# A change to a kernel

A Trainium2 kernel in raw Bass. Each change is traced through the code before it is run; then its result is given, and at the end why.

## The inputs

The reference program's inputs, by name, type and shape:

~~~text
x: float32 [8, 256, 256]
ctx_1024: float32 [8, 256, 256]
mask_BxS2_if1: int32 [8, 256]
mask_Bx1xS2_ik0: int32 [8, 1, 256]
g_xattn: float32 [4]
g_ffn: float32 [4]
L0_xattn_Wq: float32 [256, 256]
L0_xattn_Wk: float32 [256, 256]
L0_xattn_Wv: float32 [256, 256]
L0_xattn_Wcq: float32 [256, 256]
L0_xattn_Wck: float32 [256, 256]
L0_xattn_Wcv: float32 [256, 256]
L0_xattn_gamma: float32 [256]
L0_xattn_beta: float32 [256]
L0_xattn_W1: float32 [256, 256]
L0_xattn_b1: float32 [256]
L0_ffn_router_W: float32 [256, 15]
L0_ffn_router_b: float32 [15]
L0_ffn_sW1: float32 [256, 256]
L0_ffn_sb1: float32 [256]
L0_ffn_sW2: float32 [256, 256]
L0_ffn_sb2: float32 [256]
L0_ffn_eW1: float32 [15, 256, 256]
L0_ffn_eb1: float32 [15, 256]
L0_ffn_eW2: float32 [15, 256, 256]
L0_ffn_eb2: float32 [15, 256]
L1_xattn_Wq: float32 [256, 256]
L1_xattn_bq: float32 [256]
L1_xattn_Wk: float32 [256, 256]
L1_xattn_bk: float32 [256]
L1_xattn_Wv: float32 [256, 256]
L1_xattn_bv: float32 [256]
L1_xattn_Wo: float32 [256, 256]
L1_xattn_bo: float32 [256]
L1_ffn_gate_w: float32 [8, 256]
L1_ffn_expert_gate: float32 [8, 704, 256]
L1_ffn_expert_up: float32 [8, 704, 256]
L1_ffn_expert_down: float32 [8, 256, 704]
L1_ffn_shared_gate: float32 [704, 256]
L1_ffn_shared_up: float32 [704, 256]
L1_ffn_shared_down: float32 [256, 704]
L2_xattn_Wq: float32 [256, 256]
L2_xattn_bq: float32 [256]
L2_xattn_Wk: float32 [256, 256]
L2_xattn_bk: float32 [256]
L2_xattn_Wv: float32 [256, 256]
L2_xattn_bv: float32 [256]
L2_xattn_Wo: float32 [256, 256]
L2_xattn_bo: float32 [256]
L2_ffn_ln_gamma: float32 [256]
L2_ffn_ln_beta: float32 [256]
L2_ffn_Wr: float32 [8, 256]
L2_ffn_W12: float32 [8, 2048, 256]
L2_ffn_W3: float32 [8, 256, 1024]
L3_xattn_ln_gamma: float32 [256]
L3_xattn_ln_beta: float32 [256]
L3_xattn_w_q: float32 [256, 1024]
L3_xattn_w_kv: float32 [256, 2048]
L3_xattn_w_out: float32 [1024, 256]
L3_xattn_b_out: float32 [256]
L3_xattn_gate: float32 [1]
L3_ffn_shared_up: float32 [1, 256, 1024]
L3_ffn_shared_down: float32 [1, 1024, 256]
L3_ffn_routed_up: float32 [8, 256, 1024]
L3_ffn_routed_down: float32 [8, 1024, 256]
L3_ffn_router_w: float32 [256, 8]
~~~

## The kernel

This version passes the check below. Parts that the changes do not touch are left out, as marked.

~~~python
from contextlib import ExitStack
import numpy as np
import concourse.bass as bass
from concourse import mybir
from concourse.alu_op_type import AluOpType as ALU
F32 = mybir.dt.float32
F32R = mybir.dt.float32r
BF16 = mybir.dt.bfloat16
I32 = mybir.dt.int32
ACT = mybir.ActivationFunctionType
AX = mybir.AxisListType
P = 128
B = 8
S = 256
D = 256
N = B * S
T = N // P
KC = D // P
TB = S // P
BS = 128
XROWS = 64 * BS
BIG = 3.0e38
# ... lines 23 to 58 left out
        v.tensor_scalar(dst[:, t, :], src[:, t, :], st["mv"][:, t, 0:1], st["rstd"][:, t:t + 1],
                        ALU.subtract, ALU.mult)
# ... lines 61 to 65 left out
class Alloc:
# ... lines 67 to 77 left out
    def sem(self, name):
        self.sems.append(self.nc.alloc_semaphore(f"{self.name}_{name}"))
        return self.sems[-1]
def result_rows(E, K):
    return (N * K + E * (BS - 1)) // BS * BS
def moe_phase(nc, G, name, layer, E, K, FC, CG, R, NS, NRAW, EARLY, PER, glu, func, shared, w_dram, rw_dram, rb_dram=None,
# ... lines 84 to 97 left out
    UW = (2 if glu else 1) * HC
    CW = KC * UW + CG * D
# ... lines 100 to 105 left out
    NGA = 4 if LATE and glu else 8
# ... lines 107 to 114 left out
    x, ident = G["x"], G["ident"]
    tg = G["tanh_g"][:, 4 + layer:5 + layer]
    with ExitStack() as ctx:
        M = Alloc(nc, ctx, name)
        sb, ps, sem = M.sb, M.ps, M.sem
# ... lines 120 to 123 left out
        p_k, slot_r = G["p_k"], G["slot_r"]
# ... lines 125 to 135 left out
        bn, mv = (early("bn", [P, T, 6]), early("mv", [P, T, 2])) if layer == 0 else (None, G["mv"])
# ... lines 137 to 139 left out
        nT = [early(f"nT{q}", [P, KC, P]) for q in range(2)]
# ... lines 141 to 161 left out
        if LATE:
            gath = [sb(f"gath{q}", [P, K, D]) for q in range(NGA)]
        else:
            gath = [whi[:, :, :].rearrange("p r c -> p (r c)")[:, K * D * q:K * D * (q + 1)].bitcast(F32).rearrange("p (k d) -> p k d", k=K)
# ... lines 166 to 172 left out
        loaded, var_ready, rstd_ready, stats, n_ready, nt_turned, nT_ready, lg_ready = (sem(s) for s in (
# ... lines 174 to 203 left out
        def up_cols(g, k):
            at = g * CW + k * UW
            return slice(at, at + UW)
        def down_cols(g, c):
            at = g * CW + KC * UW + c * D
# ... lines 209 to 214 left out
        with nc.Block() as block:
# ... lines 216 to 250 left out
            def _(pool):
                def split_piece(u):
                    src, hi_, lo_ = pieces[u]
                    cols = raw[u % NRAW][:, 0:src.shape[1]]
# ... lines 255 to 275 left out
                if LATE:
                    at, q = loads[-1]
# ... lines 278 to 515 left out
            def _(v):
                def bc_e(a):
                    return a[:, :].rearrange("p (t o) -> p t o", o=1).broadcast_to([P, T, E])
                def moments(g):
                    if layer == 0:
                        for t in range(8 * g, 8 * g + 8):
                            v.bn_stats(bn[:, t, :], x[:, t, :])
                        v.drain()
                        for t in range(8 * g, 8 * g + 8):
                            v.bn_aggr(mv[:, t, :], bn[:, t, :])
                        v.drain()
                    r8 = slice(8 * g, 8 * g + 8)
                    v.tensor_scalar(tmp[:, r8], mv[:, r8, 1], 1e-5, None, ALU.add).then_inc(var_ready, 1)
# ... lines 529 to 836 left out
def setup_phase(nc, G, I):
    with ExitStack() as ctx:
        A = Alloc(nc, ctx, "set")
        loaded = A.sem("loaded")
        before = A.sb("before", [P, P])
# ... lines 842 to 863 left out
    G = {
        "x": A.sb("x", [P, T, D]),
        "ident": A.sb("ident", [P, P]),
        "identr": A.sb("identr", [P, P], F32R),
        "before_bf": A.sb("before_bf", [P, P], BF16),
        "ones_bf": A.sb("ones_bf", [P, P], BF16),
# ... lines 870 to 872 left out
        "p_k": [A.sb(f"p_{k}", [P, T]) for k in range(3)],
        "slot_r": A.sb("slot_r", [P, T, 3], I32),
        "tanh_g": A.sb("tanh_g", [P, 8]),
        "mv": A.sb("mv", [P, T, 2]),
# ... lines 877 to 881 left out
def moe_layer(nc, G, I, layer, jobs=(), out=None):
# ... lines 883 to 937 left out
def load_split(nc, name, jobs, st_cols, loads=None, vector_first=None, scalar_first=None, pool_work=None):
    with ExitStack() as ctx:
        A = Alloc(nc, ctx, name)
# ... lines 941 to 984 left out
def wide_phase(nc, G, I, name, layer, K, rows, weights, w, inner, gate):
# ... lines 986 to 999 left out
    with ExitStack() as ctx:
        A = Alloc(nc, ctx, name)
        sb, ps, sem = A.sb, A.ps, A.sem
        hl = lambda n, shape: [sb(f"{n}_{h}", shape, F32R) for h in ("hi", "lo")]
        x, ident = G["x"], G["ident"]
        wq, wk, wv, wo = (w[n] for n in ("q", "k", "v", "o"))
        seen = sb("seen", [P, TB])
        tg, bo, gb, gate_sb = sb("tg", [P, 1]), sb("bo", [P, D]), sb("gb", [P, 2, D]), sb("gate", [P, 1])
        bn, mv = sb("bn", [P, T, 6]), sb("mv", [P, T, 2])
        root, root2, var, minus_half = (sb(n, [P, T]) for n in ("root", "root2", "var", "minus_half"))
        gath = sb("gath", [P, TB, K, D])
        QT, KT = hl("QT", [P, H, S]), hl("KT", [P, 8, S])
        V = hl("V", [P, TB, HD])
        n_sb = sb("n", [P, TB, D])
        nT, cT = hl("nT", [P, KC, S]), hl("cT", [P, KC, S])
# ... lines 1015 to 1022 left out
        loaded, tg_ready, cleared, c_in = (sem(n) for n in ("loaded", "tg_ready", "cleared", "c_in"))
        rows_in, rows_used, mv_ready, root_ready, biased, bo_ready = (
            sem(n) for n in ("rows_in", "rows_used", "mv_ready", "root_ready", "biased", "bo_ready"))
        s_ready, m_ready, e_done, r_done, n_done, t_ready, ph_done, pl_done, pv_done, oh_done, ol_done, out_ready = (
            sem(n) for n in ("s_ready", "m_ready", "e_done", "r_done", "n_done", "t_ready", "ph_done", "pl_done", "pv_done",
                             "oh_done", "ol_done", "out_ready"))
        n_ready, rd_ready, rd_hi, rd_done = (sem(n) for n in ("n_ready", "rd_ready", "rd_hi", "rd_done"))
        CUTS = [1, B - 1]
        PIECES = [*range(K), "stats", "means"]
        TAKE = dict(zip((*range(10 - 2 * (K - 1), 12, 2), 12, 13), PIECES))
# ... lines 1033 to 1045 left out
        def bc_t(a, n):
            return a.rearrange("p (o n) -> p o n", o=1).broadcast_to([P, TB, n])
        with nc.Block() as block:
            @block.sync
            def _(sp):
                def load_c(i, lo, nxt):
                    b = i + nxt
                    srcs = [G["ctxT"][h][b] if isinstance(b, int) else
                            G["ctxT"][h][bass.ds(sp.snap(b), 1)].rearrange("o p k s -> (o p) k s") for h in range(2)]
                    if not (isinstance(i, int) and i + nxt == 0):
                        wait_own(sp, rd_ready, i, lo, nxt - 1, "V1", 1, False)
                    for h in range(2):
                        sp.dma_start(cT[h][:, :, :].bitcast(F32), srcs[h]).then_inc(c_in, 16)
# ... lines 1059 to 1160 left out
            def _(act):
# ... lines 1162 to 1180 left out
                def round_(i, lo, turn, a, pos, kind, part):
                    bank = r_ps[pos % 2]
                    both = bank[:, :].rearrange("p (c s) -> p c s", c=2)
# ... lines 1184 to 1224 left out
            def _(v):
                def take_rows(b, piece):
                    tiles = range(TB * b, TB * b + TB)
                    if piece == 0:
                        v.wait_ge(rows_in, 16 * TB * K * (b + 1))
                    v.drain()
                    if piece == "stats":
                        for t in tiles:
                            ins = v.bn_stats(bn[:, t, :], x[:, t, :])
                    elif piece == "means":
                        for t in tiles:
                            ins = v.bn_aggr(mv[:, t, :], bn[:, t, :])
                        ins.then_inc(mv_ready, 1)
                    else:
                        for t in tiles:
                            ins = v.scalar_tensor_tensor(x[:, t, :], gath[:, t % TB, piece, :], G["p_k"][piece][:, t:t + 1], x[:, t, :], ALU.mult, ALU.add)
                        if piece == K - 1:
                            ins.then_inc(rows_used, 1)
# ... lines 1243 to 1267 left out
                def moments(b):
                    tiles = range(TB * b, TB * b + TB)
                    v.drain()
                    for t in tiles:
                        v.bn_stats(bn[:, t, :], x[:, t, :])
                    v.drain()
                    for t in tiles:
                        v.bn_aggr(G["mv"][:, t, :], bn[:, t, :])
                def residual(b, t, src):
                    if t == 0:
                        v.wait_ge(biased, b + 1)
                    xt = x[:, TB * b + t, :]
                    return v.scalar_tensor_tensor(xt, src, tg[:, 0:1], xt, ALU.mult, ALU.add)
                def round_(i, lo, a, pos, kind, part):
                    bank = r_ps[pos % 2]
                    both = bank[:, :].rearrange("p (c s) -> p c s", c=2)
# ... lines 1284 to 1289 left out
                    elif kind == "nT":
                        v.tensor_tensor(nT[1][:, part, :], bank[:, 0:S], nT[0][:, part, :].bitcast(F32), ALU.subtract).then_inc(rd_done, 1)
# ... lines 1292 to 1297 left out
                    elif kind == "kT":
                        v.tensor_tensor(KT[1][:, 2 * part:2 * part + 2, :], both, KT[0][:, 2 * part:2 * part + 2, :].bitcast(F32), ALU.subtract).then_inc(rd_done, 1)
                    else:
                        half = 512 * (kind == "V1")
                        v.tensor_tensor(V[1][:, part, half:half + 512], bank[:, :], V[0][:, part, half:half + 512].bitcast(F32), ALU.subtract).then_inc(rd_done, 1)
# ... lines 1303 to 1316 left out
                v.tensor_scalar(bo[:, :], bo[:, :], tg[:, :], None, ALU.mult).then_inc(bo_ready, 1)
# ... lines 1318 to 1347 left out
            def _(pool):
                def normalize(s):
                    pool.wait_ge(r_done, s + 1)
                    pool.tensor_tensor(p_sb[s % 4][:, :, :], p_sb[s % 4][:, :, :],
                                       ri[:, s % 4, :].rearrange("p (t o) -> p t o", o=1).broadcast_to([P, TB, S]), ALU.mult).then_inc(n_done, 1)
                def fetch(b, t):
                    if b > 0 and t == 0:
                        pool.wait_ge(rows_used, b)
                    for k in range(K):
                        pool.indirect_dma_start(out=gath[:, t, k, :], out_offset=None, in_=G["rows_y"][0:rows, :],
                                                in_offset=bass.IndirectOffsetOnAxis(ap=G["slot_r"][:, TB * b + t, k:k + 1], axis=0)
                                                ).then_inc(rows_in, 16)
                def roots(b, half):
                    r2 = slice(TB * b, TB * b + TB)
                    if half == 0:
                        pool.wait_ge(mv_ready, b + 1)
# ... lines 1364 to 1378 left out
                def norm(b, piece):
                    if piece == 0 and b == 1:
                        pool.wait_ge(rd_ready, FIRST.index(("nT", 1)) + 1)
                    elif piece == 0:
                        pool.wait_ge(rd_ready, PRO + (b - 2) * NRD + [r[1:] for r in BODY].index(("nT", 1)) + 1)
                    if piece < TB:
                        at = TB * b + piece
                        pool.tensor_scalar(n_sb[:, piece, :], x[:, at, :], mv[:, at, 0:1], root2[:, at:at + 1], ALU.subtract, ALU.mult)
                        pool.drain()
                    elif piece == TB:
                        pool.tensor_tensor(n_sb[:, :, :], n_sb[:, :, :], bc_t(gb[:, 0, :], D), ALU.mult)
                        pool.drain()
                    else:
                        pool.tensor_tensor(n_sb[:, :, :], n_sb[:, :, :], bc_t(gb[:, 1, :], D), ALU.add).then_inc(n_ready, 1)
                def add_bias(b):
                    pool.tensor_tensor(x_of(b), x_of(b), bc_t(bo[:, :], D), ALU.add).then_inc(biased, 1)
# ... lines 1395 to 1399 left out
                pool.drain().then_inc(cleared, 1)
# ... lines 1401 to 1406 left out
                pool.wait_ge(bo_ready, 1)
                for s in range(LEAD - 1):
                    normalize(s)
                for i in range(B):
                    for h in range(H):
# ... lines 1412 to 1416 left out
                        if i == 0 and h in (1, 2):
                            norm(1, 2 * h - 2)
                            norm(1, 2 * h - 1)
# ... lines 1420 to 1424 left out
                        if 0 < i < B - 1 and h in (0, 1):
                            norm(i + 1, 2 * h)
                            norm(i + 1, 2 * h + 1)
                        if h == 10:
                            add_bias(i)
def small_phase(nc, G, I, name, layer, K, rows, weights, w, mask, biases, rotary):
    H, dh, L = 16, 16, 8
    NS = B * H
    scale = 0.25
    NEG = -1.0e9 if rotary else -BIG
    QB = 384 if rotary else 512
    MC = 3 if rotary else 2
# ... lines 1437 to 1460 stand in the diff
        return 2 * b + 1 + ((kind == "k") == (b > 0))
    with ExitStack() as ctx:
        A = Alloc(nc, ctx, name)
        sb, ps, sem = A.sb, A.ps, A.sem
        hl = lambda n, shape: [sb(f"{n}_{h}", shape, F32R) for h in ("hi", "lo")]
        x, ident, identr = G["x"], G["ident"], G["identr"]
        wq, wk, wv, wo = (w[n] for n in ("q", "k", "v", "o"))
# ... lines 1468 to 1474 stand in the diff
        if rotary:
            cs = sb("cs", [P, TB, 3, 8])
            tri_f, tri, ident16 = sb("tri_f", [P, P]), sb("tri", [P, 2, P], BF16), sb("ident16", [P, P], BF16)
            bad, ok16, kq = sb("bad", [P, B, TB]), sb("ok16", [P, B, TB], BF16), sb("kq", [P, B, TB])
            dg, dgc = sb("dg", [P, B, TB, P], BF16), sb("dgc", [P, B, P], BF16)
            ind = sb("ind", [P, B, P])
            r1, r2, r3, r4 = (sb(f"turn{q}", [P, TB, D]) for q in range(4))
        n_sb = sb("n", [P, TB, D])
        nT, cT = hl("nT", [P, KC, S]), hl("cT", [P, KC, S])
        qf, kf = sb("qf", [P, TB, D]), sb("kf", [P, TB, D])
        qs, ks = (sb(n, [P, TB, H, 4, dh], F32R) for n in ("qs", "ks"))
        QT = [sb(f"QT{q}", [P, 2, H // 2, S], F32R) for q in range(2)]
        KT = [sb(f"KT{q}", [P, H // 2, S], F32R) for q in range(2)]
# ... lines 1488 to 1492 left out
        ri = sb("ri", [P, 16])
        o_sb = sb("o", [P, TB, D])
        OT = hl("OT", [P, 2, S])
        s_ps = [ps(f"s{q}", [P, 512]) for q in range(2)]
        t_ps = [ps(f"t{q}", [P, 512]) for q in range(2)]
        o_ps = [ps(f"o{q}", [P, 512]) for q in range(2)]
# ... lines 1499 to 1511 stand in the diff
            return bank[:, :].rearrange("p (c s) -> p c s", c=2)
        def rotate(e, b, kind, a1, a2):
            f = qf if kind == "q" else kf
            half = lambda y, i: y[:, :, :].rearrange("p t (h e d) -> p t h e d", e=2, d=8)[:, :, :, i, :]
            tab = lambda q, n: cs[:, :, q, :].rearrange("p t (o d) -> p t o d", o=1).broadcast_to([P, TB, n, 8])
            e.tensor_tensor(a1[:, :, :].rearrange("p t (h d) -> p t h d", d=8), f[:, :, :].rearrange("p t (h d) -> p t h d", d=8), tab(0, 32), ALU.mult)
# ... lines 1518 to 1521 left out
            if kind == "q":
                e.drain()
                for t in range(TB):
                    ins = e.tensor_scalar(f[:, t, :], f[:, t, :], kq[:, b, t:t + 1], None, ALU.mult)
            return ins
        def done(kind, b, part=0):
            return USED[(kind, b, part)]
        with nc.Block() as block:
            @block.sync
            def _(sp):
                def load_c(b):
                    if b > 0:
                        sp.wait_ge(rd_ready, POS[("v", b - 1, 0)] + 1)
                    for h in range(2):
# ... lines 1536 to 1544 stand in the diff
                            n = 4 * b + part
                            sp.wait_ge(mt_done, n + 1)
                            for e in range(2):
                                sp.dma_start(QT[b % 2][64 * e + 49:64 * e + 50, e, 2 * part:2 * part + 2, :].bitcast(F32),
                                             mT[n % 2][4 * e:4 * e + 4, :].bitcast(F32)).then_inc(row_in, 16)
                        if kind == "v" and b < B - 1:
                            load_c(b + 1)
            @block.tensor
            def _(pe):
                def scores(s):
                    b, h = divmod(s, H)
                    j = h // 4
                    if h % 4 == 0:
                        pe.wait_ge(rd_act, done("qT", b, j))
                        pe.wait_ge(rd_dve, done("kT", b, j))
                    if s == H:
                        pe.wait_ge(cleared, 2)
                    if s >= 2:
                        pe.wait_ge(m_done, s - 1)
                    bank, q, k = s_ps[s % 2], QT[b % 2], KT[b % 2]
                    if rotary:
# ... lines 1566 to 1572 left out
                    mm.then_inc(s_ready, 1)
                def shifted(s):
# ... lines 1575 to 1577 left out
                    if s >= 2:
                        pe.wait_ge(e_done, s - 1)
                    bank, q, k = t_ps[s % 2], QT[b % 2], KT[b % 2]
                    if rotary:
                        if s == 0:
                            pe.wait_ge(dg_done, 1)
# ... lines 1584 to 1590 left out
                    mm.then_inc(st_ready, 1)
                def values(s):
                    b, h = divmod(s, H)
                    g, half = h % 8, s // 8
                    if h == 0:
                        pe.wait_ge(rd_dve, done("v", b))
                    if g == 0 and half >= 2:
                        pe.wait_ge(on_done, half - 1)
# ... lines 1599 to 1604 left out
                    pe.wait_ge(e_done, s + 1)
# ... lines 1606 to 1610 left out
                    for i, (t, c, at) in enumerate(blocks):
                        mm = pe.matmul(out[:, t, g, :], p[:, at:at + P], v[:, c, h, :], start=(not rotary and g == 0 and i == 0),
                                       stop=(i == len(blocks) - 1), skip_group_check=True)
                    mm.then_inc(pv_done, 1)
                def project(bank, src, w_, swap=False):
                    for t in range(TB):
                        at = (1 - t if swap else t) * P
                        for k in range(KC):
                            mm = mm3(pe, bank[:, t * D:(t + 1) * D], [y[:, k, at:at + P] for y in src], [y[:, k, :] for y in w_],
                                     k == 0, k == KC - 1)
                    return mm
                def round_(kind, b, part):
                    pos = POS[(kind, b, part)]
                    bank = r_ps[pos % 2]
                    if pos >= 2:
                        before = ROUNDS[pos - 2][1:]
                        pe.wait_ge(rd_act if before[0] in ON_ACT else rd_dve, USED[before])
                    if kind == "nT":
                        pe.wait_ge(n_ready, b + 1)
                        for k in range(KC):
                            for t in range(TB):
                                mm = pe.transpose(bank[:, k * S + t * P:k * S + (t + 1) * P], n_sb[:, t, k * P:(k + 1) * P], ident[:, :])
                    elif kind == "q":
                        pe.wait_ge(rd_dve, done("nT", b))
                        mm = project(bank, nT, wq)
                    elif kind == "k":
                        pe.wait_ge(c_in, 32 * (b + 1))
                        mm = project(bank, cT, wk)
                    elif kind == "v":
# ... lines 1640 to 1646 stand in the diff
                            for t in range(TB):
                                at = c * S + (1 - t if kind == "qT" else t) * P
                                mm = pe.transpose(bank[:, at:at + P].bitcast(F32R), flat[:, t, (2 * part + c) * P:(2 * part + c + 1) * P], identr[:, :])
                    elif kind == "mt":
                        n = 4 * b + part
                        pe.wait_ge(mq_ready, n + 1)
                        mm = pe.transpose(bank[0:8, 0:P], mm_sb[n % 2][:, :, :, :].rearrange("p e a t -> p (e a t)"), ident[:, :])
                    elif kind == "OT":
                        pe.wait_ge(on_done, 2 * b + part + 1)
                        for t in range(TB):
                            mm = pe.transpose(bank[:, t * P:(t + 1) * P], o_sb[:, t, part * P:(part + 1) * P], ident[:, :])
                    else:
                        pe.wait_ge(rd_dve, done("OT", b, 1))
# ... lines 1660 to 1666 stand in the diff
                        pe.matmul(cnt[:, :, 1], G["ones_bf"][:, :], ok16[:, :, 0], start=False, stop=True, skip_group_check=True).then_inc(counted, 1)
                    if s == -8:
                        pe.wait_ge(cleared, 1)
                        if rotary:
                            pe.wait_ge(tri_ready, 1)
                    if rotary and s == -3:
                        pe.wait_ge(dg_done, 1)
                        for q in range(2):
                            pe.matmul(o_ps[q][:, :], G["ones_bf"][:, :], dgc[:, 4 * q:4 * q + 4, :], start=True, stop=True).then_inc(ind_ready, 1)
# ... lines 1676 to 1684 left out
            def _(act):
                def weights_of(s):
                    act.wait_ge(st_ready, s + 1)
                    if s >= 3:
                        act.wait_ge(pv_done, s - 2)
                    act.activation(p_sb[s % 3][:, :], t_ps[s % 2][:, 0:QB], ACT.Exp).then_inc(e_done, 1)
                def lay_hi(b, kind):
                    f, dst = (qf, qs) if kind == "q" else (kf, ks)
                    act.wait_ge(q_ready if kind == "q" else k_ready, b + 1)
                    if b > 0:
                        act.wait_ge(rd_ready, POS[(kind + "T", b - 1, 3)] + 1)
                    src = f[:, :, :].rearrange("p t (h d) -> p (t h) d", d=dh)
                    flat = dst[:, :, :, :, :].rearrange("p t h g d -> p (t h) g d")
                    src = src.rearrange("p n (o d) -> p n o d", o=1).broadcast_to([P, TB * H, 2, dh])
                    act.activation(flat[:, :, 0:2, :] if kind == "q" else flat[:, :, 0:3:2, :], src, ACT.Copy).then_inc(laid_hi, 1)
                def round_(kind, b, part):
                    pos = POS[(kind, b, part)]
                    bank = r_ps[pos % 2]
                    if kind == "nT":
                        act.wait_ge(rd_ready, pos + 1)
                        act.activation(nT[0][:, :, :], both(bank), ACT.Copy).then_inc(nT_hi, 1)
                    elif kind == "qT":
                        act.wait_ge(rd_ready, pos + 1)
                        if b >= 2:
                            act.wait_ge(st_ready, 16 * (b - 2) + 4 * part + 4)
# ... lines 1710 to 1712 left out
                    elif kind == "mt":
                        n = 4 * b + part
                        act.wait_ge(rd_ready, pos + 1)
# ... lines 1716 to 1718 left out
                        act.drain().then_inc(mt_done, 1)
                        act.drain().then_inc(rd_act, 1)
                    elif kind == "OT":
                        act.wait_ge(rd_ready, pos + 1)
                        act.activation(OT[0][:, part, :], bank[:, 0:S], ACT.Copy).then_inc(OT_hi, 1)
                act.dma_start(mi[:, :], mask).then_inc(masks_in, 16)
                if rotary:
                    act.dma_start(cs[:, :, :, :], I["rotary"]).then_inc(tables_in, 16)
                    act.dma_start(tri_f[:, :], I["causal"][:, 0, 0:P]).then_inc(tables_in, 16)
                act.dma_start(bo[:, :], weights["bo"].rearrange("(a d) -> a d", a=1).broadcast_to([P, D])).then_inc(bo_in, 16)
# ... lines 1729 to 1745 left out
            def _(v):
                def largest(s):
                    b, h = divmod(s, H)
                    n, e, a = s // 4, h % 2, h % 4 // 2
                    v.wait_ge(s_ready, s + 1)
                    if h % 4 == (3 if rotary else 0) and n >= 2:
                        v.wait_ge(rd_ready, POS[("mt", (n - 2) // 4, (n - 2) % 4)] + 1)
                    m = m3 if rotary else mm_sb[n % 2]
                    v.tensor_reduce(m[:, e, a, :], s_ps[s % 2][:, 0:QB].rearrange("p (c k) -> p c k", c=MC), AX.X, ALU.max).then_inc(m_done, 1)
                    if h % 4 == 3:
                        if rotary:
# ... lines 1757 to 1759 left out
                        v.drain().then_inc(mq_ready, 1)
                def lay_lo(b, kind):
                    f, dst = (qf, qs) if kind == "q" else (kf, ks)
                    v.wait_ge(laid_hi, turn_of(b, kind))
                    src = f[:, :, :].rearrange("p t (h d) -> p (t h) d", d=dh)
                    flat = dst[:, :, :, :, :].rearrange("p t h g d -> p (t h) g d")
                    lo, hi = (2, 0) if kind == "q" else (1, 0)
                    v.tensor_tensor(flat[:, :, lo, :], src, flat[:, :, hi, :].bitcast(F32), ALU.subtract).then_inc(laid_lo, 1)
                def normalize(half):
                    b, g = divmod(half, 2)
                    v.wait_ge(pv_done, 8 * half + 8)
                    if half >= 2:
                        v.wait_ge(rd_ready, POS[("OT", b - 1, g)] + 1)
                    o = o_ps[half % 2][:, 0:16 * (dh + 1)].rearrange("p (n c) -> p n c", c=dh + 1)
                    v.reciprocal(ri[:, :], o[:, :, dh])
                    v.drain()
                    out = o_sb[:, :, g * P:(g + 1) * P].rearrange("p t (h d) -> p t h d", d=dh)
# ... lines 1777 to 1802 stand in the diff
                    for t in tiles:
                        v.bn_aggr(G["mv"][:, t, :], bn[:, t, :])
                def round_(kind, b, part):
                    pos = POS[(kind, b, part)]
                    bank = r_ps[pos % 2]
                    if kind == "nT":
                        v.wait_ge(nT_hi, b + 1)
                        v.tensor_tensor(nT[1][:, :, :], both(bank), nT[0][:, :, :].bitcast(F32), ALU.subtract).then_inc(rd_dve, 1)
                    elif kind in ("q", "k"):
                        v.wait_ge(rd_ready, pos + 1)
                        f, j = (qf, 0) if kind == "q" else (kf, 1)
                        if b > 0:
                            v.wait_ge(laid_hi, turn_of(b - 1, kind))
                        v.scalar_tensor_tensor(f[:, :, :], both(bank), scale if kind == "q" else 1.0, bc_t(b3[:, j, :]), ALU.mult, ALU.add)
                        v.drain().then_inc(rd_dve, 1)
                        if rotary and b == 0 and kind == "q":
                            v.wait_ge(kq_done, 1)
                            rotate(v, 0, "q", r3, r4).then_inc(q_ready, 1)
                        elif rotary:
                            v.drain().then_inc(f_raw, 1)
                        else:
                            v.drain().then_inc(q_ready if kind == "q" else k_ready, 1)
                    elif kind == "v":
                        v.wait_ge(rd_ready, pos + 1)
                        if b >= 2:
                            v.wait_ge(pv_done, 16 * (b - 1))
                        heads = lambda a: a.rearrange("p t (h d) -> p t h d", d=dh)
                        v.tensor_tensor(vp[b % 2][:, :, :, 0:dh], heads(both(bank)), heads(bc_t(b3[:, 2, :])), ALU.add).then_inc(rd_dve, 1)
                    elif kind == "kT":
                        v.wait_ge(rd_ready, pos + 1)
                        if b >= 2:
                            v.wait_ge(st_ready, 16 * (b - 2) + 4 * part + 4)
                        v.tensor_copy(KT[b % 2][:, 2 * part:2 * part + 2, :], both(bank)).then_inc(rd_dve, 1)
                    elif kind == "OT":
                        v.wait_ge(OT_hi, 2 * b + part + 1)
# ... lines 1838 to 1850 stand in the diff
                    v.tensor_scalar(flat(bad), mi[:, :], 0.0, None, ALU.is_equal)
# ... lines 1852 to 1858 stand in the diff
                    v.drain().then_inc(kq_done, 1)
# ... lines 1860 to 1866 stand in the diff
                        v.tensor_scalar(flat(kq), flat(kq), 1.0, 0.0, ALU.add, ALU.max)
# ... lines 1868 to 1892 stand in the diff
                    if b > 0:
                        pool.wait_ge(rd_ready, POS[("nT", b - 1, 0)] + 1)
                    r2 = slice(TB * b, TB * b + TB)
                    pool.wait_ge(mv_ready, b + 1)
                    pool.tensor_scalar(var[:, r2], mv[:, r2, 1], 1e-5, None, ALU.add)
                    pool.drain()
                    pool.tensor_tensor(rstd[:, r2], var[:, r2], minus_half[:, r2], ALU.pow)
                    pool.drain()
                    for t in range(TB):
                        at = TB * b + t
                        ins = pool.tensor_scalar(n_sb[:, t, :], x[:, at, :], mv[:, at, 0:1], rstd[:, at:at + 1], ALU.subtract, ALU.mult)
                    ins.then_inc(n_ready, 1)
                def fetch(b):
                    if b > 0:
                        pool.wait_ge(rows_used, b)
                    for t in range(TB):
                        for k in range(K):
# ... lines 1910 to 1926 stand in the diff
                    for e in range(2):
                        pool.drain()
                        pool.memset(QT[q][64 - 64 * e:128 - 64 * e, e, :, :].bitcast(F32), 0.0)
                fetch(0)
                pool.memset(minus_half[:, :], -0.5)
                for y in (qs, ks):
                    pool.memset(y[:, :, :, 3, :].bitcast(F32), 0.0)
                pool.drain()
                if not rotary:
                    pool.memset(qs[:, :, :, 3, 0].bitcast(F32), 1.0)
                pool.memset(ks[:, :, :, 3, 1].bitcast(F32), 1.0)
                for q in range(2):
                    pool.memset(vp[q][:, :, :, dh].rearrange("p c h -> p (c h)"), 1.0)
                pool.drain()
# ... lines 1941 to 1958 stand in the diff
                    if rotary:
                        turn_in(b, "q")
                        turn_in(b, "k")
# ... lines 1962 to 1971 stand in the diff
        return {"q": I["L1_Wq"], "k": I["L1_Wk"], "v": I["L1_Wv"], "o": I["L1_Wo"], "bo": I["L1_xattn_bo"]}
    if layer == 2:
        return {"q": I["L2_xattn_Wq"], "k": I["L2_xattn_Wk"], "v": I["L2_xattn_Wv"], "o": I["L2_Wo"], "bo": I["L2_xattn_bo"]}
    return {"q": I["L3_xattn_w_q"], "k": I["L3_w_k"], "v": I["L3_w_v"], "o": I["L3_xattn_w_out"], "bo": I["L3_xattn_b_out"]}
def attention_layer(nc, G, I, layer, w=None):
    if layer == 0:
# ... lines 1978 to 1986 left out
def single_phase(nc, G, I, name, weights, rows):
# ... lines 1988 to 1991 left out
    PRODUCTS = ["nT", "QT", "KT", "cT", "V", "S", "cKT", "pT", "A", "cV", "hT", "cQT", "cS", "cpT", "cA", "h2T", "F"]
    NP = len(PRODUCTS)
    at = PRODUCTS.index
    SPLIT = [p for p in PRODUCTS if p not in ("S", "A", "cS", "cA", "F")]
    NK = T // NT
    when = lambda k, name: k // 2 * NP + {"n": at("cA") + 0.5 - NP, "tail": NP + at("QT") + 0.5}.get(name, at(name) if name in PRODUCTS else 0)
    ORDER = sorted(((when(k, name), k, name) for k in range(NK) for name in ["n", "tail", *PRODUCTS]), key=lambda s: s[:2])
    ROWS = {"hT": 1, "h2T": 2}
    with ExitStack() as ctx:
        A = Alloc(nc, ctx, name)
        sb, sem = A.sb, A.sem
        hl = lambda n, shape: [sb(f"{n}_{h}", shape, F32R) for h in ("hi", "lo")]
        x, ident, tg = G["x"], G["ident"], G["tanh_g"][:, 0:1]
# ... lines 2005 to 2014 left out
        xT, QT, KT, V, pT, cT = (hl_u(n) for n in ("xT", "QT", "KT", "V", "pT", "cT"))
        c_raw, h2_sb = per("c_raw", [P, NT, D]), per("h2", [P, NT, D])
        st_n = [{n: sb(f"n_{n}{u}", shape) for n, shape in (("bn", [P, 4, 6]), ("mv", [P, 4, 2]), ("rstd", [P, 4]), ("tmp", [P, 4]), ("nb", [P, 4]))} for u in U]
        nm, rs, ri = (per(n, [P, NT]) for n in ("nm", "rs", "ri"))
        st = [{"bn": sb(f"bn{u}", [P, 4, 6]), "mv": sb(f"mv{u}", [P, 4, 2]), "rstd": sb(f"rstd{u}", [P, 4]), "tmp": sb(f"tmp{u}", [P, 4])} for u in U]
# ... lines 2020 to 2022 left out
        per_sem = lambda n: [sem(f"{n}{u}") for u in U]
        var_ready, rstd_ready, product, hi_done, used, n_stats, n_ready, rows_ready, m_ready, e_ready, c_in, c_out, gated, unit_done = (
            per_sem(n) for n in ("var_ready", "rstd_ready", "product", "hi_done", "used", "n_stats", "n_ready", "rows_ready", "m_ready", "e_ready", "c_in", "c_out", "gated", "unit_done"))
        loaded, zeroed = sem("loaded"), sem("zeroed")
# ... lines 2027 to 2034 left out
        with nc.Block() as block:
            @block.sync
            def _(sp):
                for dst, src in zip((gamma, beta, b1), rows):
                    sp.dma_start(dst[:, :], src.rearrange("(a d) -> a d", a=1).broadcast_to([P, D])).then_inc(loaded, 16)
# ... lines 2040 to 2045 left out
        def store_c(sp, k):
            sp.wait_ge(used[k % 2], k // 2 * NP + at("cT") + 1)
# ... lines 2048 to 2050 left out
        with nc.Block() as block:
            @block.sync
            def _(sp):
                for k in range(T // NT):
                    u = k % 2
                    if k >= 2:
                        sp.wait_ge(product[u], (k // 2 - 1) * NP + at("cT") + 1)
# ... lines 2058 to 2063 left out
                for r in range(0, XROWS, 512):
                    sp.dma_start(G["rows_x"][r:r + 512, :].rearrange("(p t) d -> p t d", p=P), zeros[:, :, :].broadcast_to([P, 4, D])).then_inc(zeroed, 16)
                sp.wait_ge(zeroed, 16 * len(range(0, XROWS, 512)))
            @block.tensor
            def _(pe):
# ... lines 2069 to 2092 left out
                for _, k, name in ORDER:
                    u, i = k % 2, k // 2
                    if name in PRODUCTS:
                        if name == "nT":
                            before(u, i, name, None)
                            pe.wait_ge(n_ready[u], i + 1)
# ... lines 2099 to 2161 left out
            def _(v):
# ... lines 2163 to 2172 left out
                def norm(u, dst, src):
                    s = st[u]
                    statistics(u, s, src, 1e-3)
                    for t in range(NT):
                        v.scalar_tensor_tensor(src[:, t, :], src[:, t, :], s["mv"][:, t, 0:1], gamma[:, :], ALU.subtract, ALU.mult)
                    v.drain()
                    v.wait_ge(rstd_ready[u], roots[u])
                    for t in range(NT):
                        ins = v.scalar_tensor_tensor(dst[:, t, :], src[:, t, :], s["rstd"][:, t:t + 1], beta[:, :], ALU.mult, ALU.add)
                    return ins
                for _, k, name in ORDER:
# ... lines 2184 to 2193 left out
                    else:
                        src = bank(u, i, name)
                        tiles = rows4(src[:, :, :])
# ... lines 2197 to 2252 left out
        G = globals_of(nc, Alloc(nc, ctx, "g"))
# ... lines 2254 to 2260 left out
        moe_layer(nc, G, I, 3, out=out)
# ... lines 2262 to 2266 left out
    I = {name[3:]: nc.dram_tensor(name, a.shape, mybir.dt.from_np(a.dtype), kind="ExternalInput").ap()
         for name, a in arrays.items()}
# ... lines 2269 to 2272 left out
~~~

## The check

Each version is built for the chip and then run in the instruction-level simulator with its race detector on. The run must end, and the outputs must be finite and agree with the reference within bounds. A version can fail by a data race, a semaphore race, a deadlock, NaN or inf, wrong values, a read of memory that it has not written, or a refusal by the build. The simulator fills memory that was never written with NaN and refuses most reads of bytes that still belong to an earlier tile. The race detector takes semaphore waits and drains, with what follows from them, as order. Queue order serves between TensorE's matmuls and transposes, except in the row-tile case below; on another engine it does not order a compute instruction's write after an earlier compute instruction's read, whatever the distance. It also counts as data races, when nothing orders them, two engines on one PSUM bank and 32-partition quadrant, reads included; two matmuls from different row tiles of one tiling mode into one bank and quadrant; and two Pool instructions in which different Q7 cores both read or both write the same 16 partitions, the cores being counted from each operand's start partition. A wait on an engine's compute instruction covers its earlier compute instructions. Most reads of SBUF or PSUM bytes last written under another tensor's name are refused, padding included.

## Change 1, to the kernel above

~~~diff
--- before.py
+++ after.py
@@ -1437,24 +1437,18 @@
     plan = [(-11, "nT", 0), (-10, "q", 0), (-9, "k", 0), (1, "v", 0), (2, "qT", 0), (4, "kT", 0), (8, "qT", 1), (9, "kT", 1),
             (11, "qT", 2), (12, "kT", 2), (13, "qT", 3), (14, "kT", 3), (13, "mt", 0), (17, "mt", 1), (21, "mt", 2), (25, "mt", 3),
             (26, "OT", 0), (34, "OT", 1), (35, "out", 0)]
-    own = [{("k", 0): -14, ("v", 0): -13, **{("kT", j): -12 for j in range(4)}, ("nT", 0): -10, ("q", 0): -9, ("v", 1): 1},
+    own = [{("k", 0): -12, ("v", 0): -11, ("nT", 0): -10, ("q", 0): -9, ("v", 1): 1},
            {("nT", 0): -7, ("q", 0): -6, ("k", 0): -5, ("qT", 0): 5, ("kT", 0): 6}] + [{}] * (B - 2)
     ROUNDS = sorted(((16 * (b - 1) + own[b].get((kind, part), at), kind, b, part) for b in range(B) for at, kind, part in plan),
                     key=lambda r: r[0])
     POS = {r[1:]: i for i, r in enumerate(ROUNDS)}
-    LAY = {(16 * (b - 1) + (-2 if (kind == "q") == (b > 0) else -1) + 5 * (b == 1)): (b, kind) for b in range(B) for kind in ("q", "k")
-           if (b, kind) != (0, "k")} | {-28: (0, "k")}
+    LAY = {(16 * (b - 1) + (-2 if (kind == "q") == (b > 0) else -1) + 5 * (b == 1)): (b, kind) for b in range(B) for kind in ("q", "k")}
     ON_ACT = ("qT", "mt")
     USED = {}
     for r in ROUNDS:
         USED[r[1:]] = 1 + sum((k in ON_ACT) == (r[1] in ON_ACT) for k, _, _ in USED)
     FIRST, LAST = ROUNDS[0][0], ROUNDS[-1][0] + 1
-    TAKE = {}
-    for b in range(B):
-        for q, piece in enumerate([*range(K), "stats", "means"]):
-            off = -20 if K == 2 else (-21, -20, -19, -16, -16)[q] if b == 2 else (-26, -25, -19, -16, -16)[q]
-            at = (-29, -11)[b] if b < 2 else 16 * (b - 1) + off
-            TAKE.setdefault(at, []).append((b, piece))
+    TAKE = [-27, -11, *(16 * (b - 1) - 20 for b in range(2, B))]
     def rounds_at(s):
         return [r[1:] for r in ROUNDS if r[0] == s]
     def turn_of(b, kind):
@@ -1468,7 +1462,6 @@
         bn, mv = sb("bn", [P, T, 6]), sb("mv", [P, T, 2])
         rstd, var, minus_half = (sb(n, [P, T]) for n in ("rstd", "var", "minus_half"))
         gath = sb("gath", [P, TB, K, D])
-        biased, bo_ready, km_ready = sem("biased"), sem("bo_ready"), sem("km_ready")
         tg, bo, b3 = sb("tg", [P, 1]), sb("bo", [P, D]), sb("b3", [P, 3, D])
         mi = sb("mi", [P, B * TB], I32)
         km = sb("km", [P, B * TB])
@@ -1499,13 +1492,14 @@
         r_ps = [ps(f"r{q}", [P, 512]) for q in range(2)]
         loaded, masks_in, tables_in, bo_in, c_in, row_in = (sem(n) for n in ("loaded", "masks_in", "tables_in", "bo_in", "c_in", "row_in"))
         rows_in, rows_used, mv_ready = (sem(n) for n in ("rows_in", "rows_used", "mv_ready"))
+        biased = sem("biased")
         masked, counted, kq_done, dg_done, ind_ready, ind_done = (
             sem(n) for n in ("masked", "counted", "kq_done", "dg_done", "ind_ready", "ind_done"))
-        n_ready, aux_q, aux_k, f_raw, q_ready, k_ready, laid_hi, laid_lo = (
-            sem(n) for n in ("n_ready", "aux_q", "aux_k", "f_raw", "q_ready", "k_ready", "laid_hi", "laid_lo"))
+        n_ready, aux_done, f_raw, q_ready, k_ready, laid_hi, laid_lo = (
+            sem(n) for n in ("n_ready", "aux_done", "f_raw", "q_ready", "k_ready", "laid_hi", "laid_lo"))
         tri_ready, cleared, rd_ready, rd_act, rd_dve, nT_hi, OT_hi = (sem(n) for n in ("tri_ready", "cleared", "rd_ready", "rd_act", "rd_dve", "nT_hi", "OT_hi"))
-        s_ready, m_done, mq_ready, mt_done, st_ready, e_done, pv_done, on_done = (
-            sem(n) for n in ("s_ready", "m_done", "mq_ready", "mt_done", "st_ready", "e_done", "pv_done", "on_done"))
+        s_ready, m_done, mq_ready, mt_done, st_ready, e_done, pv_done, on_done, x_done = (
+            sem(n) for n in ("s_ready", "m_done", "mq_ready", "mt_done", "st_ready", "e_done", "pv_done", "on_done", "x_done"))
         def bc_t(a):
             return a.rearrange("p (o n) -> p o n", o=1).broadcast_to([P, TB, D])
         def both(bank):
@@ -1536,9 +1530,9 @@
                         sp.dma_start(cT[h][:, :, :].bitcast(F32), G["ctxT"][h][b]).then_inc(c_in, 16)
                 def row(dst, src):
                     sp.dma_start(dst, src.rearrange("(a d) -> a d", a=1).broadcast_to([P, D])).then_inc(loaded, 16)
+                load_c(0)
                 for q in (1, 2, 0):
                     row(b3[:, q, :], biases[q])
-                load_c(0)
                 for s in range(FIRST, LAST):
                     for kind, b, part in rounds_at(s):
                         if kind == "mt":
@@ -1640,7 +1634,7 @@
                         mm = project(bank, cT, wv)
                     elif kind in ("qT", "kT"):
                         if part == 0:
-                            pe.wait_ge(aux_q if kind == "qT" else aux_k, b + 1)
+                            pe.wait_ge(aux_done, b + 1)
                             pe.wait_ge(laid_lo, turn_of(b, kind[0]))
                         flat = (qs if kind == "qT" else ks)[:, :, :, :, :].rearrange("p t h g d -> p t (h g d)")
                         for c in range(2):
@@ -1660,7 +1654,7 @@
                         mm = project(bank, OT, wo, swap=True)
                     mm.then_inc(rd_ready, 1)
                 for s in range(FIRST, max(LAST, NS + 2)):
-                    if rotary and s == -28:
+                    if rotary and s == -26:
                         pe.wait_ge(masked, 1)
                         cnt = t_ps[0][:, 0:B * TB].rearrange("p (b t) -> p b t", t=TB)
                         pe.matmul(cnt, G["before_bf"][:, :], ok16[:, :, :], start=True, stop=False, skip_group_check=True)
@@ -1777,26 +1771,23 @@
                     o4 = o_ps[half % 2][:, 0:16 * (dh + 1)].rearrange("p (t h c) -> p t h c", t=2, h=8)
                     r4 = ri[:, :].rearrange("p (t h o) -> p t h o", t=2, o=1).broadcast_to([P, 2, 8, dh])
                     v.tensor_tensor(out, o4[:, :, :, 0:dh], r4, ALU.mult).then_inc(on_done, 1)
-                def take_rows(b, piece):
-                    tiles = range(TB * b, TB * b + TB)
-                    if piece == 0:
-                        v.wait_ge(rows_in, 16 * TB * K * (b + 1))
-                    v.drain()
-                    if piece == "stats":
-                        for t in tiles:
-                            ins = v.bn_stats(bn[:, t, :], x[:, t, :])
-                    elif piece == "means":
-                        for t in tiles:
-                            ins = v.bn_aggr(mv[:, t, :], bn[:, t, :])
-                        ins.then_inc(mv_ready, 1)
-                    else:
-                        for t in tiles:
-                            ins = v.scalar_tensor_tensor(x[:, t, :], gath[:, t % TB, piece, :], G["p_k"][piece][:, t:t + 1], x[:, t, :], ALU.mult, ALU.add)
-                        if piece == K - 1:
-                            ins.then_inc(rows_used, 1)
+                def take_rows(b):
+                    v.wait_ge(rows_in, 16 * TB * K * (b + 1))
+                    for k in range(K):
+                        for t in range(TB):
+                            at = TB * b + t
+                            v.scalar_tensor_tensor(x[:, at, :], gath[:, t, k, :], G["p_k"][k][:, at:at + 1], x[:, at, :], ALU.mult, ALU.add)
+                        v.drain()
+                    v.drain().then_inc(rows_used, 1)
+                    for t in range(TB * b, TB * b + TB):
+                        v.bn_stats(bn[:, t, :], x[:, t, :])
+                    v.drain()
+                    for t in range(TB * b, TB * b + TB):
+                        ins = v.bn_aggr(mv[:, t, :], bn[:, t, :])
+                    ins.then_inc(mv_ready, 1)
                 def moments(b):
                     tiles = range(TB * b, TB * b + TB)
-                    v.drain()
+                    v.wait_ge(biased, b + 1)
                     for t in tiles:
                         v.bn_stats(bn[:, t, :], x[:, t, :])
                     v.drain()
@@ -1838,13 +1829,11 @@
                         v.tensor_tensor(OT[1][:, part, :], bank[:, 0:S], OT[0][:, part, :].bitcast(F32), ALU.subtract).then_inc(rd_dve, 1)
                     elif kind == "out":
                         v.wait_ge(rd_ready, pos + 1)
-                        v.wait_ge(biased, b + 1)
                         xb = x[:, TB * b:TB * b + TB, :]
-                        v.scalar_tensor_tensor(xb, both(bank), tg[:, 0:1], xb, ALU.mult, ALU.add).then_inc(rd_dve, 1)
+                        v.scalar_tensor_tensor(xb, both(bank), tg[:, 0:1], xb, ALU.mult, ALU.add)
+                        v.drain().then_inc(rd_dve, 1)
+                        v.drain().then_inc(x_done, 1)
                 v.tensor_copy(tg[:, :], G["tanh_g"][:, layer:layer + 1])
-                for e in range(2):
-                    v.memset(QT[0][64 - 64 * e:128 - 64 * e, e, :, :].bitcast(F32), 0.0)
-                v.drain().then_inc(cleared, 1)
                 v.wait_ge(masks_in, 16)
                 if rotary:
                     flat = lambda y: y[:, :, :].rearrange("p b t -> p (b t)")
@@ -1852,7 +1841,7 @@
                     v.drain()
                     v.tensor_scalar(flat(ok16), flat(bad), -1.0, 1.0, ALU.mult, ALU.add)
                     v.drain().then_inc(masked, 1)
-                v.tensor_scalar(km[:, :], mi[:, :], 0.0, NEG, ALU.is_equal, ALU.mult).then_inc(km_ready, 1)
+                v.tensor_scalar(km[:, :], mi[:, :], 0.0, NEG, ALU.is_equal, ALU.mult)
                 v.wait_ge(loaded, 48)
                 v.tensor_scalar(b3[:, 0, :], b3[:, 0, :], scale, None, ALU.mult)
                 if not rotary:
@@ -1860,7 +1849,7 @@
                 for s in range(FIRST, max(LAST, NS + 2)):
                     if 0 <= s + L < NS:
                         largest(s + L)
-                    if rotary and s == -28:
+                    if rotary and s == -26:
                         v.wait_ge(counted, 1)
                         v.tensor_tensor(flat(kq), t_ps[0][:, 0:B * TB], flat(bad), ALU.subtract)
                         v.drain()
@@ -1868,25 +1857,20 @@
                         v.drain()
                         v.tensor_scalar(flat(kq), flat(kq), 1.0, None, ALU.min)
                         v.drain().then_inc(kq_done, 1)
-                    if s == -12:
+                    if s == 0:
                         v.wait_ge(bo_in, 16)
-                        v.tensor_scalar(bo[:, :], bo[:, :], tg[:, :], None, ALU.mult).then_inc(bo_ready, 1)
-                    if rotary and s == -10:
-                        v.tensor_tensor(dg[:, :, :, :].rearrange("p b t k -> p (b t) k"), ident[:, :].rearrange("p (o k) -> p o k", o=1).broadcast_to([P, B * TB, P]),
-                                        flat(kq).rearrange("p (n o) -> p n o", o=1).broadcast_to([P, B * TB, P]), ALU.mult)
-                        v.drain()
-                        v.tensor_tensor(dgc[:, :, :], ident[:, :].rearrange("p (o k) -> p o k", o=1).broadcast_to([P, B, P]), dg[:, :, 0, :], ALU.subtract)
-                        v.drain().then_inc(dg_done, 1)
+                        v.tensor_scalar(bo[:, :], bo[:, :], tg[:, :], None, ALU.mult)
                     if s in LAY:
                         lay_lo(*LAY[s])
                     for r in rounds_at(s):
                         round_(*r)
-                    for piece in TAKE.get(s, ()):
-                        take_rows(*piece)
+                    if s in TAKE:
+                        take_rows(TAKE.index(s))
                     if s >= 9 and (s - 9) % 8 == 0 and (s - 9) // 8 < 2 * B:
                         normalize((s - 9) // 8)
-                    if s >= 19 and s % 16 == 3:
-                        moments((s - 19) // 16)
+                    if s >= 24 and s % 16 == 8:
+                        moments((s - 24) // 16)
+                moments(B - 1)
             @block.gpsimd
             def _(pool):
                 def norm(b):
@@ -1910,17 +1894,17 @@
                             pool.indirect_dma_start(out=gath[:, t, k, :], out_offset=None, in_=G["rows_y"][0:rows, :],
                                                     in_offset=bass.IndirectOffsetOnAxis(ap=G["slot_r"][:, TB * b + t, k:k + 1], axis=0)
                                                     ).then_inc(rows_in, 16)
-                def aux(b, kind):
+                def aux(b):
                     if b > 0:
-                        pool.wait_ge(rd_ready, POS[(kind + "T", b - 1, 3)] + 1)
+                        pool.wait_ge(rd_ready, POS[("kT", b - 1, 3)] + 1)
                     for t in range(TB):
                         cols = lambda y: y[:, TB * b + t:TB * b + t + 1].broadcast_to([P, H])
-                        if kind == "k":
-                            pool.tensor_copy(ks[:, t, :, 3, 0], cols(km))
-                        elif rotary:
+                        if rotary:
                             pool.tensor_copy(qs[:, t, :, 3, 0], kq[:, b, t:t + 1].broadcast_to([P, H]))
-                    pool.drain().then_inc(aux_q if kind == "q" else aux_k, 1)
+                        pool.tensor_copy(ks[:, t, :, 3, 0], cols(km))
+                    pool.drain().then_inc(aux_done, 1)
                 def add_bias(b):
+                    pool.wait_ge(x_done, b + 1)
                     xb = x[:, TB * b:TB * b + TB, :]
                     pool.tensor_tensor(xb, xb, bc_t(bo[:, :]), ALU.add).then_inc(biased, 1)
                 def clear(q):
@@ -1941,18 +1925,24 @@
                 def turn_in(b, kind):
                     pool.wait_ge(f_raw, 2 * b + (kind == "k"))
                     rotate(pool, b, kind, r1, r2).then_inc(q_ready if kind == "q" else k_ready, 1)
-                pool.wait_ge(km_ready, 1)
-                aux(0, "k")
+                norm(0)
+                pool.wait_ge(kq_done, 1)
+                aux(0)
                 if rotary:
                     pool.wait_ge(tables_in, 32)
                     turn_in(0, "k")
-                norm(0)
-                pool.wait_ge(kq_done, 1)
-                aux(0, "q")
                 fetch(1)
+                clear(0)
+                pool.drain().then_inc(cleared, 1)
+                if rotary:
+                    for b in range(B):
+                        for t in range(TB):
+                            pool.tensor_scalar(dg[:, b, t, :], ident[:, :], kq[:, b, t:t + 1], None, ALU.mult)
+                    pool.drain()
+                    for b in range(B):
+                        pool.tensor_tensor(dgc[:, b, :], ident[:, :], dg[:, b, 0, :], ALU.subtract)
+                    pool.drain().then_inc(dg_done, 1)
                 norm(1)
-                pool.wait_ge(bo_ready, 1)
-                add_bias(0)
                 for b in range(1, B):
                     if b < B - 1:
                         fetch(b + 1)
@@ -1962,10 +1952,12 @@
                     if b == 1:
                         clear(1)
                         pool.drain().then_inc(cleared, 1)
-                    aux(b, "q")
-                    aux(b, "k")
                     if b < B - 1:
                         norm(b + 1)
+                    aux(b)
+                    if b >= 2:
+                        add_bias(b - 2)
+                for b in (B - 2, B - 1):
                     add_bias(b)
 def head_sources(I, layer):
     if layer == 1:
~~~

### Trace

1. Hunks in order.
 - Schedule: batch-0 k/v rounds move to -28/-27, and kT(0,*) moves to -12, -7, -4, -2. LAY puts (0,"k") at -18, and TAKE is a list of slots.
 - `biased` is redeclared; `bo_ready` and `km_ready` go; `aux_q`/`aux_k` become `aux_done`; `x_done` is new.
 - SP issues `load_c(0)` before the biases. PE waits on `aux_done`, and the count matmuls move to -26.
 - Vector: `take_rows` takes a whole batch, `moments` waits `biased`, and "out" writes x before the bias. The QT[0] memset and dg/dgc leave this engine.
 - Pool: `aux` is merged, `add_bias` waits `x_done`, `clear(0)` and dg/dgc arrive, and `norm(0)` moves ahead of the tables wait.

2. Schedule. `16 * (b - 1) + own` gives k0 -28, v0 -27, nT0 -26, q0 -25, qT -14, -8, -5, -3. For b=1: nT -7, q -6, k -5, v 1, qT0 5. TAKE is -27, -11, -4, 12, 28, 44, 60, 76. LAY gives (0,k) -18, (0,q) -17, (1,q) 3, (1,k) 4, (2,q) 14. `turn_of` gives 1, 2, 3, 4, 5 in that order, so its counts match. The `rounds_at` lookup itself is unchanged.

3. Can the prologue hang? Vector passes k0 and v0 (PE needs `c_in` 32 and 64 only for its own batch), then `take_rows(0)` waits `rows_in` from Pool's early `fetch(0)`. `mv_ready` 1 releases `norm(0)`. PE at -26 waits `masked`, then counts. Vector reads the counts and raises `kq_done`, and nT0 and q0 follow. Pool then passes `kq_done`, `aux(0)` and `turn_in(0,"k")`, whose `f_raw` 1 came at -28. PE's pos 2 wait on k0's `rd_dve` is met. No cycle appears.

4. Next Pool trips. `fetch(1)` needs `rows_used` 1 (-27). `clear(0)` and dg follow, and `norm(1)` needs `mv_ready` 2 (-11). In loop b=1, `fetch(2)` needs `rows_used` 2, `turn_in` needs `f_raw` 2 and 3 (-6, -5), `norm(2)` needs the take at -4, and `aux(1)` needs kT(0,3) at -2. PE needs `aux_done` 2 at s=5. At -3 it needs `dg_done`, raised before `norm(1)`.

5. Middle trip b=3: `fetch(4)` needs the take at 12, `turn_in` needs 22/23, `norm(4)` the take at 28, `aux(3)` kT(2,3) at 30, and `add_bias(1)` `x_done` 2 at 35. `moments(1)` runs at 40. For b=2, `add_bias(0)` waits on s=19 and `moments(0)` runs at 24. Everything the bias waits on precedes its consumer.

6. Last trip: out(5) is at 99 and moments(5) at 104. `add_bias(6)` follows out(6) at 115, before moments(6) at 120. out(7) is at 131 with LAST=132, then `moments(B - 1)` waits `biased` 8, which the final Pool loop supplies. Each batch gets its bias once and its moments once.

7. Is x ordered between engines? "out" ends in `v.drain().then_inc(x_done, 1)`, `add_bias` waits `b + 1`, its instruction raises `biased`, and `moments` waits that. `norm(b)` read x before nT(b), which reaches "out" through `rd_ready`. bo is scaled at s=0, and the out round's drains at 19 cover it before `x_done`. The dropped `bo_ready` is thus replaced. bo + tg*proj + x is the same sum.

8. `take_rows`: each k writes x and then drains, so the next k reads landed bytes. `rows_used` sits on a drain after the gath reads, and `bn_stats` and `bn_aggr` are separated by a drain. The leading drain of `moments` is gone; its own earlier x writes are drained in "out", and bn[t] was last read at the take, with many drains between.

9. km without `km_ready`: non-rotary `kq_done` is a drain right after; the rotary one comes from later drains. `aux` then reads km and kq safely. Merged `aux` waits only for kT(b-1,3) at slot 14, and qT(b-1,3) is at 13, so PE has issued and completed it in order. tg and b3 likewise have drains before their uses.

10. QT[0] was cleared by Vector ahead of everything; `clear(0)` now comes after `aux(0)`, so ScalarE's qT(0,0) copy is unordered with it. Could they overlap? The copy lines are left out. The clear covers `[64 - 64 * e:128 - 64 * e, e]` only once per buffer while qT rewrites both buffers for b>=2, so zeros survive only if the copy stays in the opposite half. The row DMA goes to `64 * e + 49, e`, also opposite. PE at -8 waits `cleared` 1 before scores(0), and scores(16) waits 2. `clear` drains ahead of each memset and a drain follows, so shifted Q7 core mapping is separated.

11. dg and dgc on Pool: SBUF operands only, a [P,1] kq pointer, a drain between dg and dgc, then `dg_done`. Both are written before any PE read. VectorE no longer touches them. The r1/r2 scratch of `rotate` sees norm or aux drains between batches, and the q form has its own drain before the k form.

12. A moved order: Vector's `rotate(v, 0, "q", r3, r4)` reads cs. Formerly Pool's `tables_in` wait preceded `norm(0)`, giving Vector an order through n_ready and nT. Now `norm(0)` precedes that wait, and no printed Vector line waits `tables_in`. Is another path left? tri and ident16 are written by no printed Vector, Pool or PE line, so the writer is ScalarE in lines left out, and it must wait for the tables DMA. If that is ahead of its loop, as `tri_ready` suggests, then nT_hi at -26 follows it and nT lo, PE q and Vector's rotate inherit the order. Its exact place is not printed; a failure is not shown.

13. PSUM: counts use t_ps[0] at -26, long before shifted scores. The r banks keep the pos-2 waits. With kT(0) now spread, scores 0, 4, 8 and 12 run at -8, -4, 0 and 4, after kT parts at -12, -7, -4 and -2. `cleared` is now incremented by Pool alone, in order. Space barely changes.

14. Weighing: no cycle, miscount or unwritten read is found. The riskiest access is the first Vector read of cs, closed only by ScalarE's likely early tables wait; next is the QT[0] clear, closed by disjoint halves and `cleared`. The forecast is a pass, with a cs data race the main alternative.

Verdict before the run: it passes the check (chance of passing: 77 in 100).

### Result

The version passed the check. It also gave the right result on a Trainium2 chip.

## Why change 1 passed

A near version failed with a data race:

~~~text
RaceCondition: Single-core race (core 0)
READ(g_x) without proper synchronization with prior op WRITE(g_x) which is Pool instruction #238, but this READ is only synchronized with Pool instructions through #237.
Prior Instruction I-14109 :  PL TensorTensor wait:S[att1_x_done]>=1 out=[dt.float32@g_x_set:[[4096, 128], [1, 512]]] in=[dt.float32@g_x_set:[[4096, 128], [1, 512]], dt.float32@att1_bo_set:[[256, 128], [0, 2], [1, 256]]] op=AluOpType.add 
Current Instruction I-13172 : DVE BNStats out=[dt.float32@att1_bn_set:[[96, 128], [1, 6]]] in=[dt.float32@g_x_set:[[4096, 128], [1, 256]]] 
~~~

From that version to this one:

~~~diff
--- before.py
+++ after.py
@@ -1493,4 +1493,5 @@
         loaded, masks_in, tables_in, bo_in, c_in, row_in = (sem(n) for n in ("loaded", "masks_in", "tables_in", "bo_in", "c_in", "row_in"))
         rows_in, rows_used, mv_ready = (sem(n) for n in ("rows_in", "rows_used", "mv_ready"))
+        biased = sem("biased")
         masked, counted, kq_done, dg_done, ind_ready, ind_done = (
             sem(n) for n in ("masked", "counted", "kq_done", "dg_done", "ind_ready", "ind_done"))
@@ -1787,5 +1788,5 @@
                 def moments(b):
                     tiles = range(TB * b, TB * b + TB)
-                    v.drain()
+                    v.wait_ge(biased, b + 1)
                     for t in tiles:
                         v.bn_stats(bn[:, t, :], x[:, t, :])
@@ -1868,6 +1869,7 @@
                     if s >= 9 and (s - 9) % 8 == 0 and (s - 9) // 8 < 2 * B:
                         normalize((s - 9) // 8)
-                    if s >= 19 and s % 16 == 3:
-                        moments((s - 19) // 16)
+                    if s >= 24 and s % 16 == 8:
+                        moments((s - 24) // 16)
+                moments(B - 1)
             @block.gpsimd
             def _(pool):
@@ -1905,5 +1907,5 @@
                     pool.wait_ge(x_done, b + 1)
                     xb = x[:, TB * b:TB * b + TB, :]
-                    pool.tensor_tensor(xb, xb, bc_t(bo[:, :]), ALU.add)
+                    pool.tensor_tensor(xb, xb, bc_t(bo[:, :]), ALU.add).then_inc(biased, 1)
                 def clear(q):
                     for e in range(2):
~~~

The riskiest place is the bias, which is now added to `x` on Pool after "out" instead of before it, while Vector's `moments` reads the same `x`. Three links order this.

- "out" ends in `v.drain().then_inc(x_done, 1)`, and `add_bias(b)` waits `x_done, b + 1`.
- The bias add itself carries `.then_inc(biased, 1)`.
- `moments(b)` begins with `v.wait_ge(biased, b + 1)`.

Each batch increments `biased` once, in batch order, so the count names the batch.

The near version lacked the last two links and began `moments` with `v.drain()`. A drain on Vector does not wait for Pool. It also ran `moments(0)` at s = 19, the slot of out(0). Its message names the pair: Pool's TensorTensor I-14109, waiting `att1_x_done>=1`, writes `g_x`, and DVE BNStats I-13172 reads it, synchronized only through Pool #237. That is `add_bias(0)` against the statistics of `moments`. The need for a cross-engine wait comes from the message and from the skill's account of independent engines.

The waits do not hang. `add_bias(0)` follows kT(1,3) at 14 and the take at 12, before `moments(0)` at 24. `add_bias(1)` follows the take at 28 and kT(2,3) at 30, before `moments(1)` at 40. The last call, `moments(B - 1)`, comes after out(7) at 131, and Pool's final loop supplies its `biased` 8.

The trace in hindsight. Step 7 decides the case: it gives the chain from "out" through `x_done` and `biased` to `moments`, the very link the near version lacked. Steps 5 and 6 recount correctly: 24, 40, 104, 120 and 131, with `LAST` 132.

Step 12 rests on left-out ScalarE lines and a guess about `tri_ready`. Step 10 partly rests on the left-out qT copy. The pass shows that the checker found the table reads and the QT[0] clear ordered or disjoint, but it does not show which line does it. The separate chip run gave the right result, though one run cannot prove an ordering.

To carry over. Then check that the reader's slot comes after everything the updating engine must wait for first.
